# A change to a kernel

A Trainium2 kernel in raw Bass. Each change is traced through the code before it is run; then its result is given, and at the end why.

## The inputs

From the reference program:

~~~python
kernel_name = 'mk_flamingo_gated_d1_seqx_r8_3f3221'
~~~

The reference program's inputs, by name, type and shape:

~~~text
x: float32 [8, 256, 256]
ctx_2048: float32 [8, 1601, 256]
g_xattn: float32 [1]
g_ffn: float32 [1]
L0_xattn_ln_w: float32 [256]
L0_xattn_ln_b: float32 [256]
L0_xattn_wq: float32 [2048, 256]
L0_xattn_wq_scale: float32 []
L0_xattn_q_in_scale: float32 [256]
L0_xattn_wqx: float32 [2048, 256]
L0_xattn_wqx_scale: float32 []
L0_xattn_qx_in_scale: float32 [256]
L0_xattn_wk: float32 [1024, 256]
L0_xattn_wk_scale: float32 []
L0_xattn_k_in_scale: float32 [256]
L0_xattn_wv: float32 [1024, 256]
L0_xattn_wv_scale: float32 []
L0_xattn_v_in_scale: float32 [256]
L0_xattn_w_kv_x: float32 [2048, 256]
L0_xattn_qln_w: float32 [128]
L0_xattn_qln_b: float32 [128]
L0_xattn_kln_w: float32 [128]
L0_xattn_kln_b: float32 [128]
L0_xattn_qxln_w: float32 [128]
L0_xattn_qxln_b: float32 [128]
L0_xattn_kxln_w: float32 [128]
L0_xattn_kxln_b: float32 [128]
L0_xattn_wproj: float32 [256, 4096]
L0_xattn_proj_w_scale: float32 []
L0_xattn_proj_in_scale: float32 []
L0_xattn_proj_smooth: float32 [4096]
L0_ffn_router_w: float32 [8, 256]
L0_ffn_gate_up_proj: float32 [8, 256, 1024]
L0_ffn_down_proj: float32 [8, 512, 256]
L0_ffn_shared_gate_w: float32 [256, 512]
L0_ffn_shared_up_w: float32 [256, 512]
L0_ffn_shared_down_w: float32 [512, 256]
~~~

## The kernel

This version passes the check below. Parts that the changes do not touch are left out, as marked.

~~~python
from contextlib import ExitStack
import concourse.bass as bass
from concourse import mybir
ALU = mybir.AluOpType
ACT = mybir.ActivationFunctionType
AX_X = mybir.AxisListType.X
AX_XY = mybir.AxisListType.XY
F32 = mybir.dt.float32
F16 = mybir.dt.float16
BF16 = mybir.dt.bfloat16
U16 = mybir.dt.uint16
I32 = mybir.dt.int32
P = 128
B, S, H = 8, 256, 256
SC = 1601
G, HPG, D = 8, 2, 128
CK = H // P
ST = S // P
# ... lines 19 to 27 left out
E, I = 8, 512
FC = I // P
LEAD = 2
RING = 3
STEP_JOBS = {0: ["SP0", "KV0"], 1: ["SP1", "KV1"], 2: ["KV2", "KV3"], 3: ["KV4", "KV5"], 4: ["KV6", "OT"], 5: ["ST0"],
             6: ["ST1", "KT0"], 7: ["MS0"], 8: ["MS1", "KT1"], 9: ["MX0", "MX1"], 10: ["NS", "MX2", "MX3"],
# ... lines 34 to 37 left out
ROW_JOBS = G * (PREP_JOBS + 1) + 4
# ... lines 39 to 54 left out
class Jobs:
    def __init__(self, half, const):
        self.half, self.const = half, const
    def slot(self):
        return self.const % 2
    def released_before(self):
        return self.half + self.const // 2
    def ready(self):
        return self.half * 2 + (self.const + 1)
    def back(self, n):
        return Jobs(self.half, self.const - n)
    def step(self):
        self.const += 1
def plan(engine, fori):
    every = PREP_JOBS + 1
    engine.body(-1, G - 1, Jobs(0, 0), attend=False, phase_a=True, new_row=True, ot=False)
    at = PREP_JOBS + 2
    engine.body(0, 0, Jobs(0, at), ot=False)
    at += PREP_JOBS
    def rest(b, last):
        half = b * (ROW_JOBS // 2)
        engine.body(b, 1, Jobs(half, at))
        with fori(0, 2) as i:
            engine.body(b, i * 2 + 2, Jobs(half + i * every, at + every), parity=0, pair=i + 1)
            engine.body(b, i * 2 + 3, Jobs(half + i * every, at + 2 * every), parity=1, pair=i + 1)
        engine.body(b, 6, Jobs(half, at + 5 * every), phase_a=not last)
        engine.body(b, 7, Jobs(half, at + 6 * every + (0 if last else 2)), prep=not last, new_row=not last)
        return half, at + 7 * every + (0 if last else 2)
    with fori(0, B - 1) as b:
        half, n = rest(b, False)
        engine.body(b + 1, 0, Jobs(half, n), pj=True)
    half, n = rest(B - 1, True)
    engine.tail(B - 1, Jobs(half, n - PREP_JOBS))
NEWTON = 3
RSQRT_STEPS = 1 + 3 * NEWTON
def rsqrt(nc, out, v, t, wait):
    yield wait(nc.vector.tensor_scalar(out.bitcast(I32), v.bitcast(I32), -0.5, float(0x5F3759DF), ALU.mult, ALU.add))
    for _ in range(NEWTON):
# ... lines 93 to 96 left out
def moments(nc, stats, n, mean, rstd, tmp, eps, wait):
    me, mo, ve, vo = (stats[:, :, i] for i in (1, 4, 2, 5))
    nc.vector.tensor_tensor(tmp[0], me, mo, ALU.add)
    nc.vector.tensor_tensor(tmp[1], me, mo, ALU.subtract)
# ... lines 101 to 106 left out
def attention_block(nc, a, x1_dram, inv_smooth, slots):
    with ExitStack() as ctx:
        def sb(name, shape, dt):
            return ctx.enter_context(nc.sbuf_tensor(name, shape, dt))
        def sem(name):
            return ctx.enter_context(nc.semaphore(name))
# ... lines 113 to 154 left out
        with nc.sbuf_tensor("w_stage", [P, 4, WC], F32) as w_stage, \
                nc.sbuf_tensor("w_mean", [P, 2, G], F32) as w_mean, nc.sbuf_tensor("scale_in", [P, 4, H], F32) as scale_in, \
                nc.sbuf_tensor("smooth_in", [P, 2, G * 4 * D // P], F32) as smooth_in, nc.Block() as block:
            @block.sync
            def _(sp):
# ... lines 160 to 173 left out
            @block.scalar
            def _(act):
                seen = 0
                for n, (src, hi, lo) in enumerate(loads):
# ... lines 178 to 181 left out
                    nc.scalar.activation(hi, w_stage[:, n % 4, :], ACT.Copy).then_inc(w_hi, 1)
                act.wait_ge(small_loaded, 64)
                nc.scalar.activation(col("coef"), col("gate"), ACT.Tanh).then_inc(coef_step, 1)
            @block.vector
            def _(dve):
# ... lines 187 to 189 left out
                for n, (src, hi, lo) in enumerate(loads):
# ... lines 191 to 193 left out
                    else:
# ... lines 195 to 200 left out
                        nc.vector.tensor_tensor(k_cols, k_cols, w_mean[:, 1, :].unsqueeze(2).to_broadcast([P, G, D]), ALU.subtract)\
                            .then_inc(w_centered, 1)
                        dve.wait_ge(w_hi, seen_hi)
                        nc.vector.tensor_tensor(lo, w_stage[:, n % 4, :], hi, ALU.subtract).then_inc(w_part, 1)
# ... lines 205 to 217 left out
            @block.gpsimd
            def _(pool):
# ... lines 220 to 334 left out
        def order(steps, attend, phase_a):
            if attend or not phase_a:
                return steps
            return [sum(ROUND_JOBS.values(), [])] + [[n for n in names if n[:2] != "XA"] for names in steps]
        class PE(Body):
            def __init__(self, pe):
                self.pe, self.seen = pe, {}
            def start(self, jobs):
                if not (isinstance(jobs.half, int) and jobs.released_before() == 0):
                    self.pe.wait_ge(slot_free[jobs.slot()], jobs.released_before())
                return work[:, jobs.slot(), :]
            def job(self, name, jobs):
# ... lines 347 to 356 left out
                elif kind == "SP":
                    if j == 0 and self.new_row:
                        pe.wait_ge(*self.seen["XA1"])
                    for lo_col, n, t in ((0, 2 * D, 0), (2 * D, D, 1), (3 * D, D, 2), (4 * D, 2 * D, 3)):
                        for i in range(2 * CK):
                            src = (xq_hi, xq_lo)[i % 2]
                            last = nc.tensor.matmul(w[:, lo_col:lo_col + n], src[:, t, i // 2, j * P:(j + 1) * P],
                                                    w_self[:, i // 2, bass.ds(self.wg * GW + lo_col, n)],
                                                    start=(i == 0), stop=(i == 2 * CK - 1))
                elif kind == "KV":
                    pe.wait_ge(ctx_split, (self.row + 1) * CK)
                    t0, n = KV_TILES[j]
                    for t in range(t0, t0 + n):
                        r = rows_of(t)
                        o = w[0:r, (t - t0) * 2 * D:(t - t0 + 1) * 2 * D]
                        for i in range(3 * CK):
                            c, part = i // 3, i % 3
                            last = nc.tensor.matmul(o, (ctx_hi, ctx_hi, ctx_lo)[part][:, c, t * P:t * P + r],
                                                    (wkv_hi, wkv_lo, wkv_hi)[part][:, c, bass.ds(self.wg * 2 * D, 2 * D)],
                                                    start=(i == 0), stop=(i == 3 * CK - 1))
                elif kind == "ST":
# ... lines 378 to 380 left out
                elif kind == "KT":
# ... lines 382 to 386 left out
                elif kind == "MX":
# ... lines 388 to 393 left out
                elif kind == "MS":
# ... lines 395 to 399 left out
                elif kind in ("NS", "NC"):
# ... lines 401 to 405 left out
                elif kind == "OT":
# ... lines 407 to 410 left out
                elif kind == "PJ":
# ... lines 412 to 490 left out
        class ACTE(Body):
            def __init__(self, act):
                self.act = act
            def job(self, name, jobs):
# ... lines 495 to 500 left out
                if kind == "XA":
                    wb = w[:, 0:512].bitcast(BF16).rearrange("p (n s) -> p n s", s=S)
                    for i in range(4):
                        n = j * 4 + i
                        last = nc.scalar.activation(xq_hi[:, n // CK, n % CK, :], wb[:, i, :], ACT.Copy, scale=col("in_scale", n))
                    last.then_inc(xq_hi_done, 1)
                elif kind == "SP":
                    nc.scalar.activation(raw_self[:, j, :], w[:, 0:GW], ACT.Copy).then_inc(raw_self_done, 1)
                    nc.scalar.activation(v_hi[:, pp, j, 0:D], w[:, 3 * D:4 * D], ACT.Copy, scale=col("wv_s"))\
                        .then_inc(vself_hi_done, 1)
                elif kind == "KV":
# ... lines 512 to 514 left out
                    nc.scalar.activation(raw_k[0:r, t0:t0 + n, :], o[:, :, 0:D], ACT.Copy)
                    nc.scalar.activation(v_hi[0:r, pp, ST + t0:ST + t0 + n, 0:D], o[:, :, D:2 * D], ACT.Copy).then_inc(kv_evac, 1)
# ... lines 517 to 522 left out
                elif kind == "ST":
# ... lines 524 to 530 left out
                elif kind == "KT":
# ... lines 532 to 537 left out
                elif kind in ("NS", "NC"):
                    at = Q if kind == "NC" else 0
                    nc.scalar.activation(neg_max[:, pp, at:at + Q], w[0:1, 0:Q], ACT.Copy).then_inc(free, 1)
                elif kind == "OT":
                    self.out_turned(w, free)
                jobs.step()
            def split_ctx(self, c):
                self.act.wait_ge(ctx_loaded, self.b * (16 * CK) + 16 * (CK + c + 1))
                nc.scalar.activation(ctx_hi[:, c, :], ctx_in[:], ACT.Copy).then_inc(ctx_hi_done, 1)
            def out_turned(self, w, free):
                g = self.cat_g
                nc.scalar.activation(catT[:, bass.ds(g * 4, 4), :].rearrange("p c s -> p (c s)"), w.bitcast(BF16)[:, 0:1024],
                                     ACT.Copy).then_inc(free, 1)
# ... lines 551 to 588 left out
        class DVE(Body):
# ... lines 590 to 596 left out
            def norm_tokens(self):
# ... lines 598 to 604 left out
                for rnd in range(2):
# ... lines 606 to 608 left out
                    for i, _ in enumerate(moments(nc, x_stats[:], H, x_mean[:], x_rstd[:], [x_tmp[:, i] for i in range(4)],
# ... lines 610 to 612 left out
                    for st in range(ST):
                        last = nc.vector.tensor_scalar(xt[:, st, :], xt[:, st, :], x_mean[:, st:st + 1], x_rstd[:, st:st + 1],
                                                       ALU.subtract, ALU.mult)
# ... lines 616 to 636 left out
            def job(self, name, jobs):
# ... lines 638 to 641 left out
                if kind == "XA":
                    wb = w[:, 0:512].bitcast(BF16).rearrange("p (n s) -> p n s", s=S)
                    dve.wait_ge(xq_hi_done, (self.b + 1) * 2 + (j + 1))
                    for i in range(4):
                        n = j * 4 + i
                        last = nc.vector.scalar_tensor_tensor(
                            out=xq_lo[:, n // CK, n % CK, :], in0=wb[:, i, :], scalar=col("in_scale", n),
                            in1=xq_hi[:, n // CK, n % CK, :], op0=ALU.mult, op1=ALU.subtract)
                    last.then_inc(free, 1)
                elif kind == "SP":
                    dve.wait_ge(vself_hi_done, self.pr * ST + j + 1)
                    nc.vector.scalar_tensor_tensor(out=v_lo[:, pp, j, :], in0=w[:, 3 * D:4 * D], scalar=col("wv_s"),
                                                   in1=v_hi[:, pp, j, 0:D], op0=ALU.mult, op1=ALU.subtract).then_inc(free, 1)
                    for i, c in enumerate((0, 1, 2, 4, 5)):
                        last = nc.vector.bn_stats(stats[:, j * 5 + i, :], raw_self[:, j, c * P:(c + 1) * P])
                elif kind == "KV":
# ... lines 658 to 661 left out
                    nc.vector.tensor_tensor(v_lo[0:r, pp, ST + t0:ST + t0 + n, :], o[:, :, D:2 * D],
                                            v_hi[0:r, pp, ST + t0:ST + t0 + n, 0:D], ALU.subtract).then_inc(free, 1)
                    for t in range(t0, t0 + n):
                        last = nc.vector.bn_stats(stats[0:r, 10 + t, :], raw_k[0:r, t, :])
                    if j == len(KV_TILES) - 1:
                        for _ in self.norms(last, 1):
# ... lines 668 to 670 left out
                    if j in NORM_JOBS:
                        for _ in range(8):
                            next(self.chain, None)
                elif kind == "ST":
# ... lines 675 to 678 left out
                    nc.vector.tensor_tensor(selfT_lo[:, pp, :, tokens], selfT_f[:, :, tokens], selfT_hi[:, pp, :, tokens],
                                            ALU.subtract).then_inc(selfT_lo_done, 1)
                elif kind == "KT":
# ... lines 682 to 685 left out
                    if j == 1:
                        dve.wait_ge(kxT_hi_done, self.pr * 2 + 2)
                        nc.vector.tensor_tensor(kxT_lo[:, pp, c0:c0 + n], kxT_f[:, c0:c0 + n], kxT_hi[:, pp, c0:c0 + n],
                                                ALU.subtract).then_inc(kxT_lo_done, 1)
                elif kind == "MX":
# ... lines 691 to 695 left out
                elif kind == "MS":
# ... lines 697 to 702 left out
                elif kind == "PJ":
# ... lines 704 to 709 left out
            def norms(self, last, half):
                lo, hi = ((0, 10 + KT_TILES[0][1]), (10 + KT_TILES[0][1], 10 + CT))[half]
                dve, base = self.dve, self.pr * STAT_STEPS + half * (STAT_STEPS // 2)
# ... lines 713 to 722 left out
            def norm_self(self, last):
# ... lines 724 to 726 left out
                for i, c in enumerate((0, 1, 2, 4, 5)):
                    o = raw_self[:, 0, c * P:(c + 1) * P]
                    ins = nc.vector.tensor_scalar(o, o, mean[:, i:i + 1], rstd[:, i:i + 1], ALU.subtract, ALU.mult)
# ... lines 730 to 737 left out
            def low(self, k, ahead=0):
                r = P if k < ST else rows_of(k - ST)
                self.dve.wait_ge(exp_done, (self.pr if ahead else self.at) * NT + (k + 1 + EXP_CREDIT))
                nc.vector.tensor_tensor(p_lo[0:r, k % RING, :], p_f[0:r, k % RING, :], p_hi[0:r, k % RING, :], ALU.subtract)\
# ... lines 742 to 765 left out
            def split_ctx(self, c):
                self.dve.wait_ge(ctx_hi_done, self.b * CK + (CK + c + 1))
                nc.vector.tensor_tensor(ctx_lo[:, c, :], ctx_in[:], ctx_hi[:, c, :], ALU.subtract).then_inc(ctx_split, 1)
            def body(self, b, g, jobs, attend=True, prep=True, ot=True, phase_a=False, new_row=False, pj=False, parity=None, pair=None):
# ... lines 770 to 774 left out
                if not attend:
                    for _ in tokens:
# ... lines 777 to 815 left out
        class Pool(Body):
# ... lines 817 to 821 left out
            def round_difference(self, dst, n, summed, done):
                self.pool.wait_ge(summed, n + 1)
                nc.gpsimd.tensor_tensor(dst, q_sum[:], q_mag[:], ALU.subtract).then_inc(done, 1)
# ... lines 825 to 830 left out
            def body(self, b, g, jobs, attend=True, prep=True, ot=True, phase_a=False, new_row=False, pj=False, parity=None, pair=None):
# ... lines 832 to 837 left out
                for k, names in enumerate(steps):
                    if attend and k % 2 == 0 and k + 1 < NT:
# ... lines 840 to 842 left out
                        nc.gpsimd.tensor_tensor(p_lo[0:r, m % RING, :], p_f[0:r, m % RING, :], p_hi[0:r, m % RING, :],
                                                ALU.subtract).then_inc(plo_pool, 1)
                    if prep and k in NORM_TILES:
                        t0, t1 = NORM_TILES[k][0], sum(NORM_TILES[k])
                        half = int(t0 > 0)
                        pool.wait_ge(stat_step, self.pr * STAT_STEPS + (half + 1) * (STAT_STEPS // 2))
# ... lines 849 to 859 left out
                    for name in names:
                        if name == "KT0":
# ... lines 862 to 865 left out
                            nc.gpsimd.tensor_tensor(kxT_lo[:, self.pp, c0:c0 + n], kxT_f[:, c0:c0 + n],
                                                    kxT_hi[:, self.pp, c0:c0 + n], ALU.subtract).then_inc(kxT_lo_done, 1)
# ... lines 868 to 872 left out
        class SP(Body):
            def __init__(self, sp):
                self.sp = sp
            def load_chunk(self, row, c):
                self.sp.dma_start(ctx_in[:], a["ctxT"][bass.ds(row, 1), c * P:(c + 1) * P, :].rearrange("a p n -> p (a n)"))\
                    .then_inc(ctx_loaded, 16)
            def load_tokens(self, row, to, done):
                self.sp.dma_start(to[:], a["x"][bass.ds(row, 1)].rearrange("a (t p) n -> p (a t) n", p=P)).then_inc(done, 16)
            def body(self, b, g, jobs, attend=True, prep=True, ot=True, phase_a=False, new_row=False, pj=False, parity=None, pair=None):
# ... lines 882 to 897 left out
                if prep:
# ... lines 899 to 901 left out
                    sp.dma_start(smooth[:, self.pp, :], inv_smooth[bass.ds(gp, 1), :].partition_broadcast(P).rearrange("p a n -> p (a n)"))\
                        .then_inc(smooth_loaded[self.pp], 16)
                if pj:
                    names = sum(body_jobs(attend, prep, ot, phase_a, pj), [])
                    self.residual(b - 1, Jobs(jobs.half, jobs.const + names.index("PJ1")))
            def residual(self, row, pj1):
# ... lines 908 to 911 left out
                sp.dma_start(x1_dram[bass.ds(row, 1)].rearrange("a (t p) n -> p (a t) n", p=P), x_res[:]).then_inc(x1_stored, 16)
            def tail(self, b, jobs):
                self.residual(b, Jobs(jobs.half, jobs.const + 2))
        with nc.Block() as block:
            @block.sync
            def _(sp):
# ... lines 918 to 923 left out
            @block.tensor
            def _(pe):
                pe.wait_ge(init_done, 2)
                plan(PE(pe), pe.Fori)
            @block.scalar
            def _(act):
                act.wait_ge(init_done, 2)
                plan(ACTE(act), act.Fori)
            @block.vector
            def _(dve):
# ... lines 934 to 943 left out
            @block.gpsimd
            def _(pool):
                plan(Pool(pool), pool.Fori)
TG = 4
NG = B * ST // TG
TOK = TG * P
TT = B * ST
U = E + 1
NB = TT + E - 1
# ... lines 953 to 955 left out
SHARED_FIRST = 3
STEPS = [("shared", r, c) for r in range(SHARED_FIRST) for c in range(FC)] + [("block", j, 0) for j in range(NB)]\
    + [("shared", r, c) for r in range(SHARED_FIRST, NG) for c in range(FC)]
NS = len(STEPS)
def experts_block(nc, a, x1, x_slots, y_slots, out):
    with ExitStack() as ctx:
        def sb(name, shape, dt):
            return ctx.enter_context(nc.sbuf_tensor(name, shape, dt))
        def sem(name):
            return ctx.enter_context(nc.semaphore(name))
        ident = sb("e_ident", [P, P], F32)
        before = sb("e_before", [P, P], BF16)
        every = sb("e_every", [P, P], BF16)
        gu_hi = sb("gu_hi", [P, CK, U * 2 * I], F16)
        gu_lo = sb("gu_lo", [P, CK, U * 2 * I], F16)
        dn_hi = sb("dn_hi", [P, FC, U * H], F16)
        dn_lo = sb("dn_lo", [P, FC, U * H], F16)
# ... lines 973 to 986 left out
        bT_hi = sb("e_bT_hi", [P, 2, CK, P], F16)
        bT_lo = sb("e_bT_lo", [P, 2, CK, P], F16)
        yb = sb("e_yb", [P, 2, H], F32)
        silu = sb("e_silu", [P, 2, TOK], F32)
        h_f = sb("e_h_f", [P, 2, TOK], F32)
        h_hi = sb("e_h_hi", [P, 2, TOK], F16)
        h_lo = sb("e_h_lo", [P, 2, TOK], F16)
# ... lines 994 to 1017 left out
        gu = ctx.enter_context(nc.psum_tensor("gu", [P, 2, 2, TOK], F32))
# ... lines 1019 to 1027 left out
        router_hi_done = sem("e_router_hi")
        router_done = sem("e_router_done")
        gate_done = sem("e_gate_done")
        x_loaded = [sem(f"e_x{r}_loaded") for r in range(NG)]
        norm_step = sem("e_norm_step")
        normed = sem("e_normed")
        turned = sem("e_turned")
        xT_hi_done = sem("e_xT_hi_done")
        xT_done = sem("e_xT_done")
        logits_done = sem("e_logits_done")
        route_step = sem("e_route_step")
        sig_done = sem("e_sig_done")
        hot_done = sem("e_hot_done")
        ranked = sem("e_ranked")
        expert_done = sem("e_expert_done")
        slot_done = sem("e_slot_done")
        xr_done = sem("e_xr_done")
        scattered = sem("e_scattered")
        xb_loaded = [sem(f"e_xb{i}_loaded") for i in range(3)]
        b_turned = sem("e_b_turned")
        bT_hi_done = sem("e_bT_hi_done")
        bT_done = sem("e_bT_done")
        gu_done = sem("e_gu_done")
        silu_done = sem("e_silu_done")
# ... lines 1052 to 1057 stand in the diff
        yb_stored = [sem("e_yb0_stored"), sem("e_yb1_stored")]
        gathered = [sem(f"e_gathered{r}") for r in range(NG)]
        y_added = sem("e_y_added")
        stored = sem("e_stored")
        NORM_STEPS = 1 + MOMENT_STEPS + 1
        DVE_PARTS = tuple(n for n in range(WP, PARTS) if n % 3 == 0)
        def lo_before(n):
            dve = sum(1 for m in DVE_PARTS if m < n)
            return n - dve, dve
        def staged(n):
            s = stage[:, n % STAGE, :]
            return s if n % WP < CK else s.rearrange("p (c n) -> p c n", c=FC)
        def part(n):
            u, i = n // WP, n % WP
# ... lines 1072 to 1077 stand in the diff
            if dve:
                engine.wait_ge(w_lo_dve, dve)
        with nc.Block() as block:
            @block.sync
            def _(sp):
                def load_part(n):
                    u, i = n // WP, n % WP
                    if n >= STAGE:
                        wait_parts(sp, n - STAGE + 1)
                    if i < CK:
                        src = a["w_gu"][u, i * P:(i + 1) * P, :]
                    else:
                        src = a["w_dn"][u].rearrange("(c p) n -> p c n", p=P)
                    sp.dma_start(staged(n), src).then_inc(w_loaded[n % STAGE], 16)
                for r in range(NG):
                    sp.dma_start(xs[:, r * TG:(r + 1) * TG], x1[r * (TG // ST):(r + 1) * (TG // ST)]
                                 .rearrange("b (t p) n -> p (b t) n", p=P)).then_inc(x_loaded[r], 16)
                    if r == 0:
                        for n in range(WP):
                            load_part(n)
                        sp.dma_start(router[:], a["router"].rearrange("(c p) e -> p c e", p=P)).then_inc(small_loaded, 16)
                        sp.dma_start(gate[:, 0:1], a["g_ffn"].partition_broadcast(P)).then_inc(small_loaded, 16)
                for n in range(WP, PARTS):
                    load_part(n)
# ... lines 1102 to 1114 left out
                for r in range(NG):
                    if r < SHARED_FIRST:
                        sp.wait_ge(y_added, r + 1)
                    else:
                        sp.wait_ge(group_taken, r + 1)
                    sp.dma_start(out[r * (TG // ST):(r + 1) * (TG // ST)].rearrange("b (t p) n -> p (b t) n", p=P),
                                 xs[:, r * TG:(r + 1) * TG]).then_inc(stored, 16)
                sp.wait_ge(stored, 16 * NG)
            @block.tensor
            def _(pe):
                def turn_group(r):
                    pe.wait_ge(normed, r + 1)
                    if r >= 1:
                        pe.wait_ge(xT_done, r)
                    for t in range(TG):
                        for k in range(CK):
                            last = nc.tensor.transpose(turn[:, k, t * P:(t + 1) * P], xn[:, r * TG + t, k * P:(k + 1) * P], ident[:])
                    last.then_inc(turned, 1)
                def turn_block(j):
                    pe.wait_ge(xb_loaded[j % 3], 16 * (j // 3 + 1))
                    if j >= 2:
                        pe.wait_ge(bT_done, j - 1)
                    for k in range(CK):
                        last = nc.tensor.transpose(turn[:, j % 2, k * P:(k + 1) * P], xb[:, j % 3, k * P:(k + 1) * P], ident[:])
# ... lines 1139 to 1146 stand in the diff
                        if s == 0:
                            pe.wait_ge(w_lo_pool, CK)
                        for half in range(2):
                            for i in range(3 * CK):
                                k, p = i // 3, i % 3
                                o = half * I + c * P
                                last = nc.tensor.matmul(gu[:, s % 2, half, :], (gu_hi, gu_lo, gu_hi)[p][:, k, o:o + P],
                                                        (xT_hi, xT_hi, xT_lo)[p][:, k, n * TOK:(n + 1) * TOK],
                                                        start=(i == 0), stop=(i == 3 * CK - 1))
                    else:
                        if n == 0:
                            wait_parts(pe, PARTS)
# ... lines 1159 to 1175 stand in the diff
                                pe.wait_ge(w_lo_pool, WP)
                            elif n < SHARED_FIRST:
                                pe.wait_ge(group_taken, n)
                            else:
                                pe.wait_ge(group_taken, n)
                                pe.wait_ge(y_taken, NB)
                        for t in range(TG):
                            for i in range(3):
                                last = nc.tensor.matmul(acc[:, t, :], (h_hi, h_hi, h_lo)[i][:, s % 2, t * P:(t + 1) * P],
                                                        (dn_hi, dn_lo, dn_hi)[i][:, c, 0:H],
                                                        start=(c == 0 and i == 0 and t % 2 == 0),
                                                        stop=(c == FC - 1 and i == 2), skip_group_check=True)
                    else:
                        if n < 2:
                            pe.wait_ge(group_taken, SHARED_FIRST)
                        else:
                            pe.wait_ge(y_taken, n - 1)
                        e = self_expert[n]
                        for m in range(FC):
                            for i in range(3):
                                last = nc.tensor.matmul(acc[:, (n % 2) * 2, :], (h_hi, h_hi, h_lo)[i][:, s % 2, m * P:(m + 1) * P],
                                                        (dn_hi, dn_lo, dn_hi)[i][:, m, bass.ds(e * H, H)],
                                                        start=(m == 0 and i == 0), stop=(m == FC - 1 and i == 2))
                    last.then_inc(down_done, 1)
                def logits():
                    pe.wait_ge(xT_done, NG)
# ... lines 1202 to 1211 left out
                    flat = hot[:].rearrange("p t e -> p (t e)")
                    nc.tensor.matmul(turn[:, 1, 0:TT * E], before[:], flat, start=True, stop=False, skip_group_check=True)
                    for t in range(TT - 1):
                        o = turn[:, 1, (t + 1) * E:TT * E].rearrange("p (t e) -> p t e", e=E)
                        nc.tensor.matmul(o, every[:], hot[:, t:t + 1, :].to_broadcast([P, TT - 1 - t, E]),
                                         start=False, stop=(t == TT - 2), skip_group_check=True)
                    nc.tensor.matmul(turn[:, 1, TT * E:2 * TT * E], every[:], flat, start=False, stop=True, skip_group_check=True)\
                        .then_inc(ranked, 1)
                self_expert = {}
                def load_expert(j):
                    if j == 0:
                        pe.wait_ge(expert_done, 1)
                    self_expert[j] = pe.value_load(expert[0:1, j:j + 1], min_val=0, max_val=E)
                pe.wait_ge(tables_made, 1)
                turn_group(0)
                gate_up(0)
                turn_group(1)
                gate_up(1)
                turn_group(2)
                for s in range(NS):
                    if s == 1:
                        turn_group(3)
                    if s == 2:
                        logits()
# ... lines 1236 to 1241 stand in the diff
                            if STEPS[ahead][1] == 0:
                                turn_block(0)
# ... lines 1244 to 1250 stand in the diff
                    act.wait_ge(w_loaded[n % STAGE], 16 * (n // STAGE + 1))
                    nc.scalar.activation(part(n)[0], staged(n), ACT.Copy).then_inc(w_hi, 1)
                def turned_hi(r):
                    act.wait_ge(turned, r + 1)
                    nc.scalar.activation(xT_hi[:, :, r * TOK:(r + 1) * TOK], turn[:], ACT.Copy).then_inc(xT_hi_done, 1)
                def block_hi(j):
                    act.wait_ge(b_turned, j + 1)
                    nc.scalar.activation(bT_hi[:, j % 2], turn[:, j % 2, 0:CK * P].rearrange("p (k n) -> p k n", k=CK), ACT.Copy)\
                        .then_inc(bT_hi_done, 1)
                def gate_silu(s):
                    act.wait_ge(gu_done, s + 1)
                    if s >= 2:
# ... lines 1263 to 1272 stand in the diff
                    if j >= 2:
                        act.wait_ge(yb_stored[j % 2], 16 * (j // 2))
                    nc.scalar.activation(yb[:, j % 2, :], acc[:, (j % 2) * 2, :], ACT.Copy, scale=gate[:, 1:2]).then_inc(y_taken, 1)
                for n in range(WP):
                    split_hi(n)
                act.wait_ge(small_loaded, 32)
                nc.scalar.activation(router_hi[:], router[:], ACT.Copy).then_inc(router_hi_done, 1)
                nc.scalar.activation(gate[:, 1:2], gate[:, 0:1], ACT.Tanh).then_inc(gate_done, 1)
                turned_hi(0)
                n = WP
                for s in range(NS):
                    if s < 3:
                        turned_hi(s + 1)
                    gate_silu(s)
                    if s == 3:
                        act.wait_ge(logits_done, 1)
                        act.wait_ge(route_step, 1)
                        nc.scalar.activation(sig[:], top[:], ACT.Tanh, scale=0.5).then_inc(sig_done, 1)
                    for _ in range(3):
                        if n < PARTS and s >= 1:
                            split_hi(n)
# ... lines 1294 to 1308 stand in the diff
                    dve.wait_ge(w_hi, n + 1)
                    hi, lo = part(n)
                    nc.vector.tensor_tensor(lo, staged(n), hi, ALU.subtract).then_inc(w_lo_dve, 1)
                n_norm = [0]
                def norm_wait(ins):
                    n_norm[0] += 1
                    ins.then_inc(norm_step, 1)
                    dve.wait_ge(norm_step, n_norm[0])
                def norm(r):
                    t0, t1 = r * TG, (r + 1) * TG
                    dve.wait_ge(x_loaded[r], 16)
                    for t in range(t0, t1):
                        last = nc.vector.bn_stats(stats[:, t, :], xs[:, t, :])
                    norm_wait(last)
                    for _ in moments(nc, stats[:, t0:t1], H, mean[:, t0:t1], rstd[:, t0:t1], [tmp[:, i, t0:t1] for i in range(4)],
                                     eps[:, t0:t1], norm_wait):
                        pass
                    for t in range(t0, t1):
                        last = nc.vector.tensor_scalar(xn[:, t, :], xs[:, t, :], mean[:, t:t + 1], rstd[:, t:t + 1],
                                                       ALU.subtract, ALU.mult)
                    last.then_inc(normed, 1)
                def turned_lo(r):
                    dve.wait_ge(xT_hi_done, r + 1)
                    nc.vector.tensor_tensor(xT_lo[:, :, r * TOK:(r + 1) * TOK], turn[:], xT_hi[:, :, r * TOK:(r + 1) * TOK],
                                            ALU.subtract).then_inc(xT_done, 1)
                def block_lo(j):
                    dve.wait_ge(bT_hi_done, j + 1)
                    nc.vector.tensor_tensor(bT_lo[:, j % 2], turn[:, j % 2, 0:CK * P].rearrange("p (k n) -> p k n", k=CK),
                                            bT_hi[:, j % 2], ALU.subtract).then_inc(bT_done, 1)
# ... lines 1338 to 1345 stand in the diff
                        dve.wait_ge(gate_done, 1)
                    if r == NG - 1:
                        dve.wait_ge(y_added, NG)
                    x = xs[:, r * TG:(r + 1) * TG]
                    ins = nc.vector.scalar_tensor_tensor(out=x, in0=acc[:], scalar=gate[:, 1:2], in1=x, op0=ALU.mult, op1=ALU.add)
                    ins.then_inc(group_taken, 1)
                def add_routed(r):
                    dve.wait_ge(gathered[r], 16 * TG)
                    if r < SHARED_FIRST:
                        dve.wait_ge(group_taken, r + 1)
                    x = xs[:, r * TG:(r + 1) * TG]
                    nc.vector.tensor_tensor(x, x, xn[:, r * TG:(r + 1) * TG], ALU.add).then_inc(y_added, 1)
                m = [0]
                def route(ins):
                    m[0] += 1
                    ins.then_inc(route_step, 1)
                    dve.wait_ge(route_step, m[0])
                over_e = [P, TT, E]
                def choose():
                    lg = turn[:, 0, 0:TT * E].rearrange("p (t e) -> p t e", e=E)
                    dve.wait_ge(logits_done, 1)
                    route(nc.vector.tensor_reduce(top[:], lg, AX_X, ALU.max))
                    route(nc.vector.tensor_tensor(cand[:], lg, top[:].unsqueeze(2).to_broadcast(over_e), ALU.is_equal))
                    dve.wait_ge(tables_made, 1)
# ... lines 1370 to 1378 left out
                def assign():
# ... lines 1380 to 1387 left out
                    route(nc.vector.tensor_tensor(begin[:], end[:], used[:], ALU.subtract))
# ... lines 1389 to 1394 left out
                    route(nc.vector.tensor_tensor(past[:], end[0:1].unsqueeze(1).to_broadcast([1, NB, E]), number[:], ALU.is_le))
                    route(nc.vector.tensor_reduce(expert_f[:], past[:], AX_X, ALU.add))
                    nc.vector.tensor_scalar(expert[:], expert_f[:], float(E - 1), 1.0, ALU.min, ALU.add).then_inc(expert_done, 1)
                norm_wait(nc.vector.memset(eps[:], EPS))
                norm(0)
                norm(1)
                turned_lo(0)
                norm(2)
                dve.wait_ge(router_hi_done, 1)
                nc.vector.tensor_tensor(router_lo[:], router[:], router_hi[:], ALU.subtract).then_inc(router_done, 1)
                parts = list(DVE_PARTS)
                for s in range(NS):
                    if s < 3:
                        if s == 1:
                            norm(3)
                        turned_lo(s + 1)
                    hidden(s)
                    if s == 3:
                        choose()
                        scaled(0, 4)
                    if s == 4:
                        scaled(4, 10)
                    if s == 5:
                        scaled(10, TT)
# ... lines 1419 to 1424 stand in the diff
                        block_lo(0)
                    if ahead < NS and STEPS[ahead][0] == "block" and STEPS[ahead][1] + 1 < NB:
# ... lines 1427 to 1434 stand in the diff
                def split_lo(n):
                    pool.wait_ge(w_hi, n + 1)
                    hi, lo = part(n)
                    nc.gpsimd.tensor_tensor(lo, staged(n), hi, ALU.subtract).then_inc(w_lo_pool, 1)
                def hidden_lo(s):
                    pool.wait_ge(h_hi_done, s + 1)
                    nc.gpsimd.tensor_tensor(h_lo[:, s % 2, :], h_f[:, s % 2, :], h_hi[:, s % 2, :], ALU.subtract).then_inc(h_split, 1)
                nc.gpsimd.memset(ident[:], 0.0).then_inc(table_step, 1)
                nc.gpsimd.memset(before[:], 1.0).then_inc(table_step, 1)
                nc.gpsimd.memset(every[:], 1.0)
                nc.gpsimd.memset(upto[:], 0.0).then_inc(table_step, 1)
                for e in range(E):
                    nc.gpsimd.memset(order[:, :, e:e + 1], float(e - E))
                for t in range(TT):
                    nc.gpsimd.memset(fill[:, :, t:t + 1], float(t * P))
                for j in range(NB):
                    nc.gpsimd.memset(number[:, j, :], float(j))
                pool.wait_ge(table_step, 3)
                for e in range(E):
                    nc.gpsimd.memset(upto[:, e, 0:e + 1], 1.0)
                nc.gpsimd.affine_select(out=before[:], in_=before[:], compare_op=ALU.is_gt, fill=0.0, base=0,
                                        pattern=[[1, P]], channel_multiplier=-1)
                nc.gpsimd.affine_select(out=ident[:], in_=ident[:], compare_op=ALU.not_equal, fill=1.0, base=0,
                                        pattern=[[-1, P]], channel_multiplier=1).then_inc(tables_made, 1)
                parts = [n for n in range(PARTS) if n not in DVE_PARTS]
# ... lines 1460 to 1466 stand in the diff
                    if s == 6:
                        pool.wait_ge(slot_done, 1)
                        for t in range(TT):
                            pool.wait_ge(xr_done, t + 1)
                            nc.gpsimd.indirect_dma_start(out=x_slots, out_offset=bass.IndirectOffsetOnAxis(ap=slot[:, t:t + 1], axis=0),
                                                         in_=xn[:, t, :], in_offset=None).then_inc(scattered, 16)
                    if s == NS - FC:
                        pool.wait_ge(yb_stored[0], 16 * ((NB + 1) // 2))
                        pool.wait_ge(yb_stored[1], 16 * (NB // 2))
                        for t in range(TT):
                            nc.gpsimd.indirect_dma_start(out=xn[:, t, :], out_offset=None, in_=y_slots,
                                                         in_offset=bass.IndirectOffsetOnAxis(ap=slot[:, t:t + 1], axis=0))\
                                .then_inc(gathered[t // TG], 16)
def program(nc, a, out):
    inv_smooth = nc.dram_tensor("inv_smooth", (G, 4 * D), F32, kind="Internal").ap()
    x1 = nc.dram_tensor("x1", (B, S, H), F32, kind="Internal").ap()
    x_slots = nc.dram_tensor("x_slots", (NB * P, H), F32, kind="Internal").ap()
    y_slots = nc.dram_tensor("y_slots", (NB * P, H), F32, kind="Internal").ap()
    attention_block(nc, a, x1, inv_smooth, x_slots)
    experts_block(nc, a, x1, x_slots, y_slots, out)
_IN_SCALES = ["L0_xattn_q_in_scale", "L0_xattn_k_in_scale", "L0_xattn_v_in_scale", "L0_xattn_qx_in_scale"]
def kernel(**inputs):
    import numpy as np
    import concourse.bacc as bacc
# ... lines 1491 to 1527 left out
~~~

## The check

Each version is built for the chip and then run in the instruction-level simulator with its race detector on. The run must end, and the outputs must be finite and agree with the reference within bounds. A version can fail by a data race, a semaphore race, a deadlock, NaN or inf, wrong values, a read of memory that it has not written, or a refusal by the build. The simulator fills memory that was never written with NaN and refuses most reads of bytes that still belong to an earlier tile.

## Change 1, to the kernel above

~~~diff
--- before.py
+++ after.py
@@ -1052,6 +1052,8 @@
         h_made = sem("e_h_made")
         h_hi_done = sem("e_h_hi_done")
         h_split = sem("e_h_split")
+        hT_done = sem("e_hT_done")
+        b_split = sem("e_b_split")
         down_done = sem("e_down_done")
         group_taken = sem("e_group_taken")
         y_taken = sem("e_y_taken")
@@ -1072,6 +1074,12 @@
             if i < CK:
                 return tuple(w[:, i, u * (2 * I):(u + 1) * (2 * I)] for w in (gu_hi, gu_lo))
             return tuple(w[:, :, u * H:(u + 1) * H] for w in (dn_hi, dn_lo))
+        shared_before = [sum(1 for kind, _, _ in STEPS[:s] if kind == "shared") for s in range(NS + 1)]
+        def wait_split(engine, s):
+            if STEPS[s][0] == "shared":
+                engine.wait_ge(h_split, shared_before[s] + 1)
+            else:
+                engine.wait_ge(b_split, STEPS[s][1] + 1)
         def wait_parts(engine, n):
             pool, dve = lo_before(n)
             engine.wait_ge(w_lo_pool, pool)
@@ -1139,8 +1147,10 @@
                     last.then_inc(b_turned, 1)
                 def gate_up(s):
                     kind, n, c = STEPS[s]
-                    if s >= 2:
+                    if s >= 2 and STEPS[s - 2][0] == "shared":
                         pe.wait_ge(h_made, s - 1)
+                    elif s >= 2:
+                        pe.wait_ge(b_split, STEPS[s - 2][1] + 1)
                     if kind == "shared":
                         if c == 0:
                             pe.wait_ge(xT_done, n + 1)
@@ -1159,17 +1169,20 @@
                         e = self_expert[n]
                         pe.wait_ge(bT_done, n + 1)
                         for half in range(2):
-                            for m in range(FC):
-                                for i in range(3 * CK):
-                                    k, p = i // 3, i % 3
-                                    last = nc.tensor.matmul(gu[:, s % 2, half, m * P:(m + 1) * P],
-                                                            (gu_hi, gu_lo, gu_hi)[p][:, k, bass.ds(e * (2 * I) + (half * I + m * P), P)],
-                                                            (bT_hi, bT_hi, bT_lo)[p][:, n % 2, k, :],
-                                                            start=(i == 0), stop=(i == 3 * CK - 1))
+                            for i in range(3 * CK):
+                                k, p = i // 3, i % 3
+                                last = nc.tensor.matmul(gu[:, s % 2, half, :], (bT_hi, bT_hi, bT_lo)[p][:, n % 2, k, :],
+                                                        (gu_hi, gu_lo, gu_hi)[p][:, k, bass.ds(e * (2 * I) + half * I, I)],
+                                                        start=(i == 0), stop=(i == 3 * CK - 1))
                     last.then_inc(gu_done, 1)
+                def turn_hidden(s):
+                    pe.wait_ge(h_made, s + 1)
+                    for m in range(FC):
+                        last = nc.tensor.transpose(gu[:, s % 2, 0, m * P:(m + 1) * P], h_f[:, s % 2, m * P:(m + 1) * P], ident[:])
+                    last.then_inc(hT_done, 1)
                 def down(s):
                     kind, n, c = STEPS[s]
-                    pe.wait_ge(h_split, s + 1)
+                    wait_split(pe, s)
                     if kind == "shared":
                         if c == 0:
                             if s == 0:
@@ -1236,6 +1249,10 @@
                     if s == 5:
                         ranks()
                     ahead = s + 2
+                    if STEPS[s][0] == "block":
+                        turn_hidden(s)
+                    if s >= 1 and STEPS[s - 1][0] == "block":
+                        down(s - 1)
                     if ahead < NS:
                         if STEPS[ahead][0] == "block":
                             load_expert(STEPS[ahead][1])
@@ -1244,7 +1261,8 @@
                         gate_up(ahead)
                         if STEPS[ahead][0] == "block" and STEPS[ahead][1] + 1 < NB:
                             turn_block(STEPS[ahead][1] + 1)
-                    down(s)
+                    if STEPS[s][0] == "shared":
+                        down(s)
             @block.scalar
             def _(act):
                 def split_hi(n):
@@ -1263,10 +1281,14 @@
                         act.wait_ge(h_made, s - 1)
                     nc.scalar.activation(silu[:, s % 2, :], gu[:, s % 2, 0, :], ACT.Silu).then_inc(silu_done, 1)
                 def hidden_hi(s):
-                    act.wait_ge(h_made, s + 1)
                     if s >= 2:
                         act.wait_ge(down_done, s - 1)
-                    nc.scalar.activation(h_hi[:, s % 2, :], h_f[:, s % 2, :], ACT.Copy).then_inc(h_hi_done, 1)
+                    if STEPS[s][0] == "shared":
+                        act.wait_ge(h_made, s + 1)
+                        nc.scalar.activation(h_hi[:, s % 2, :], h_f[:, s % 2, :], ACT.Copy).then_inc(h_hi_done, 1)
+                    else:
+                        act.wait_ge(hT_done, STEPS[s][1] + 1)
+                        nc.scalar.activation(h_hi[:, s % 2, :], gu[:, s % 2, 0, :], ACT.Copy).then_inc(h_hi_done, 1)
                 def take_block(s):
                     j = STEPS[s][1]
                     act.wait_ge(down_done, s + 1)
@@ -1294,15 +1316,15 @@
                             n += 1
                     kind, j, c = STEPS[s]
                     ahead = s + 2
+                    if s >= 2 and STEPS[s - 2][0] == "block":
+                        if s == 2 + SHARED_FIRST * FC:
+                            act.wait_ge(gate_done, 1)
+                        take_block(s - 2)
+                    hidden_hi(s)
                     if ahead < NS and STEPS[ahead][0] == "block" and STEPS[ahead][1] == 0:
                         block_hi(0)
                     if ahead < NS and STEPS[ahead][0] == "block" and STEPS[ahead][1] + 1 < NB:
                         block_hi(STEPS[ahead][1] + 1)
-                    hidden_hi(s)
-                    if s >= 1 and STEPS[s - 1][0] == "block":
-                        if s == 1 + SHARED_FIRST * FC:
-                            act.wait_ge(gate_done, 1)
-                        take_block(s - 1)
             @block.vector
             def _(dve):
                 def split_lo(n):
@@ -1338,8 +1360,11 @@
                 def hidden(s):
                     dve.wait_ge(silu_done, s + 1)
                     if s >= 2:
-                        dve.wait_ge(h_split, s - 1)
+                        wait_split(dve, s - 2)
                     nc.vector.tensor_tensor(h_f[:, s % 2, :], silu[:, s % 2, :], gu[:, s % 2, 1, :], ALU.mult).then_inc(h_made, 1)
+                def hidden_lo(s):
+                    dve.wait_ge(h_hi_done, s + 1)
+                    nc.vector.tensor_tensor(h_lo[:, s % 2, :], gu[:, s % 2, 0, :], h_hi[:, s % 2, :], ALU.subtract).then_inc(b_split, 1)
                 def take_group(r, s):
                     dve.wait_ge(down_done, s + 1)
                     if r == 0:
@@ -1419,6 +1444,8 @@
                         assign()
                     if s >= 2 and parts:
                         split_lo(parts.pop(0))
+                    if STEPS[s][0] == "block":
+                        hidden_lo(s)
                     ahead = s + 2
                     if ahead < NS and STEPS[ahead][0] == "block" and STEPS[ahead][1] == 0:
                         assert not parts
@@ -1427,8 +1454,8 @@
                         block_lo(STEPS[ahead][1] + 1)
                     if s >= 1 and STEPS[s - 1][0] == "shared" and STEPS[s - 1][2] == FC - 1:
                         take_group(STEPS[s - 1][1], s - 1)
-                    if STEPS[s][0] == "shared" and STEPS[s][1] == NG - 1:
-                        add_routed(STEPS[s][2])
+                for r in range(NG):
+                    add_routed(r)
                 take_group(NG - 1, NS - 1)
             @block.gpsimd
             def _(pool):
@@ -1460,7 +1487,8 @@
                 for _ in range(WP):
                     split_lo(parts.pop(0))
                 for s in range(NS):
-                    hidden_lo(s)
+                    if STEPS[s][0] == "shared":
+                        hidden_lo(s)
                     for _ in range(2):
                         if parts and s >= 1:
                             split_lo(parts.pop(0))
~~~

### Trace

1. The diff, hunk by hunk.
- Two semaphores, `hT_done` and `b_split`.
- `shared_before` and `wait_split`: `h_split` now counts shared steps only, `b_split` counts block steps.
- `gate_up(s)`: a new guard on `gu[:, s % 2]`; block operands are swapped, giving a [token, I] layout.
- `turn_hidden`: four transposes of `h_f` into `gu[:, s % 2, 0]`. `down` uses `wait_split`.
- PE loop: `turn_hidden(s)` and `down(s - 1)` come before `gate_up(ahead)`; only shared steps do `down(s)` at the end.
- ACT: block `hidden_hi` reads `gu` instead of `h_f`; `take_block(s - 2)` and `hidden_hi` move ahead of `block_hi`.
- DVE: `hidden` uses `wait_split`; a new `hidden_lo`; `add_routed` moves after the loop.
- Pool: `hidden_lo` for shared steps only.

2. Constants: TT=16, NB=23, NG=4, FC=4, CK=2, TOK=I=512. Steps 0–11 are shared, 12–34 are blocks 0–22, 35–38 are shared group 3, and NS=39.

3. Are the swapped operands legal and right? Stationary is `bT_*[:, n % 2, k, :]`, [128, 128]; moving is `gu_*[:, k, bass.ds(e * 1024 + half * 512, 512)]`. The output `gu[:, s % 2, half, :]` is 512 fp32, one bank of 2 KiB. With e ≤ 8 the last column is 8·1024+1024=9216=U·2I, in bounds. The sum over i=0..5 pairs hi·hi, hi·lo, lo·hi for k=0 and k=1, with `start` only at i=0. Rows are tokens and columns are hidden units.

4. Does the layout come back for `down`? `h_f[:, s % 2, m * P:(m + 1) * P]` is [token, unit of m]; its transpose is [unit, token] at columns m·128. `down` takes `h_hi[:, s % 2, m * P:(m + 1) * P]` as stationary with contraction over units, and `dn[:, m, ...]` carries the same units. The shapes agree. The four fp32 transposes share one bank, which the Trainium skill's PSUM page allows because nothing accumulates there. `ident` is fp32, made under `tables_made`, which PE waits for at its start.

5. Can the transposes overwrite live data? They write `gu` half 0 after `h_made >= s + 1`. `h_made` of s follows `silu_done` of s, so ACT has read half 0 and DVE has read half 1. `last.then_inc(hT_done, 1)` sits on the last transpose, and the TensorE page says matmuls complete in program order, so one increment covers all four.

6. Same-bank readers: ACT copies half 0 after `hT_done`, then DVE `hidden_lo` waits `h_hi_done >= s + 1`. They are ordered, not concurrent. The next PE write of that bank is `gate_up(s + 2)`, which for a block s waits `b_split >= j + 1`. For s+2=12 and 13 the predecessors 10, 11 are shared and `h_made` suffices, since their hi/lo work reads `h_f`. For 35 and 36 the predecessors are blocks 21, 22: values 22 and 23. No PSUM conflict results.

7. DVE `hidden_lo` operands: one PSUM fp32 input, one SBUF fp16 input, SBUF fp16 output. Only one input is in PSUM, so the two-PSUM-input warning does not apply.

8. Buffer reuse of `h_f`, `h_hi`, `h_lo`. `hidden(12)` waits `h_split >= 11` (shared_before[10]=10). `hidden(14)` waits `b_split >= 1`, which implies the transposes of step 12 ended. `hidden(37)` waits `h_split >= shared_before[35]+1 = 13`, and Pool's 13th increment is step 35. `hidden(38)` waits 14. `h_hi[s % 2]` waits `down_done >= s - 1`; `h_lo`, on either writer, follows `h_hi_done` and so inherits that. The hand-over from DVE step 33 to Pool step 35 is ordered through `down(33)`.

9. Is the `down_done` order still by step? `down(11)` at PE trip 11; trip 12 does none; trip 13 does `down(12)`; trip 34 does `down(33)`; trip 35 does `down(34)` then `down(35)`. The counts 1..39 stay in step order, so the waits of `take_block`, `take_group` and `hidden_hi` mean what they meant.

10. Deadlock, first block trip. PE 12: `turn_hidden(12)` needs DVE `hidden(12)`, which needs `silu` of 12 from `gate_up(12)` at PE trip 10. `gate_up(14)` needs `b_split` 1, from DVE 12, from ACT `hidden_hi(12)`, which needs `hT_done` 1 and `down_done` 11, that is `down(10)`. ACT's `block_hi(3)` comes after `hidden_hi(12)`, so it does not stand in front. Would the old ACT order have blocked? Yes, and the move removes it: `turn_block(3)` is behind `gate_up(14)`.

11. Trip 13: `down(12)` needs `group_taken` 3. DVE does `take_group(2, 11)` at the end of trip 12, after `hidden_lo(12)`; `turn_hidden(13)` needs the later `hidden(13)`, so this has already gone by. Middle trip s=20: PE `down(19)`, block 7, needs `y_taken` 6 (blocks 0–5, the last being step 17), taken at ACT 19 after `down(17)` at PE 18. No cycle.

12. Output stores: `take_block(j)` needs `yb_stored` of j−2, and the SP lines 1102–1114 are left out. Could SP's order tie a load of `xb` to a store now one trip later? `turn_block(j)` runs at PE trip 9+j for j ≥ 1. In the old code `block_hi(j)` preceded `take_block` of block j−4 in ACT trip 9+j, so a load j could safely follow only store j−5 or earlier. Now block j−5 (step 7+j) is taken at ACT trip 9+j, ahead of `block_hi(j)`, and its `down` is at PE trip 8+j. The same order stays feasible. In the other direction, `take_block(j)` could rely on turns up to j+4 before, and PE trip 13+j still reaches that without ACT trip 14+j. The left-out order cannot be read, but the bounds match.

13. The end: PE 35 `down(34)` then `gate_up(37)` on `h_made` 36, then `down(35)` on `h_split` 13 and `y_taken` 23. ACT takes block 22 at trip 36, after `gate_silu(36)`, whose `gate_up` is at PE 34. Pool trip 35 does `hidden_lo(35)` before waiting for all `yb` stores, so PE is not starved of `h_split` 13; 14 follows the gathers, which depend only on stores of blocks.

14. `add_routed(0..3)` after the loop waits `gathered[r]`; `take_group(3, 38)` comes later and waits `y_added` 4. `group_taken` 1–3 are met by trip 12. SP's output stores wait the same counts. `gate_done` is waited at s=14, the first `take_block`.

15. Semaphores: `h_split` is raised only by Pool, `b_split` only by DVE, `hT_done` only by PE, each monotone. `self_expert` values: at trip s three are live, as before, since `down(s - 1)` precedes `load_expert`. Could padded rows spoil a block through `turn_hidden`? `turn_block` already sends every row of `xb` on to `block_hi` and `gate_up`, so non-finite padding would already matter before `turn_hidden`. The fill itself is in left-out lines.

16. Weighing: no fault is found in layout, ordering or operand legality. The riskiest new access is PE overwriting `gu[:, s % 2, 0]` with transposes and then with `gate_up(s + 2)`; it is closed by `pe.wait_ge(h_made, s + 1)` and `pe.wait_ge(b_split, STEPS[s - 2][1] + 1)`. The remaining doubt is the unseen SP order. The forecast is that the version should pass.

Verdict before the run: it passes the check (chance of passing: 90 in 100).

### Result

The version passed the check. It also gave the right result on a Trainium2 chip.

## Why change 1 passed

A near version deadlocked:

~~~text
DeadlockException: Deadlock detected!
simulate(): machine quiescent with 10 timeline(s) still parked — deadlock:
  Core 0: ACT waits for PE, PE waits for DVE, DVE waits for ACT.
  The program has branches, so an instruction said to be still to come may never run.
  Core 0: ACT is stuck at I-17625 (Activation, kernel.py:1276): e_b_turned (Sem196) is 3 and must be >= 4. PE I-15025 (Matmult, kernel.py:1146) would add 1, but comes 23 instructions after I-14977, where PE is stuck; 19 more instructions would add to it.
[cut]
~~~

From that version to this one:

~~~diff
--- before.py
+++ after.py
@@ -1317,13 +1317,13 @@
                     kind, j, c = STEPS[s]
                     ahead = s + 2
+                    if s >= 2 and STEPS[s - 2][0] == "block":
+                        if s == 2 + SHARED_FIRST * FC:
+                            act.wait_ge(gate_done, 1)
+                        take_block(s - 2)
+                    hidden_hi(s)
                     if ahead < NS and STEPS[ahead][0] == "block" and STEPS[ahead][1] == 0:
                         block_hi(0)
                     if ahead < NS and STEPS[ahead][0] == "block" and STEPS[ahead][1] + 1 < NB:
                         block_hi(STEPS[ahead][1] + 1)
-                    hidden_hi(s)
-                    if s >= 2 and STEPS[s - 2][0] == "block":
-                        if s == 2 + SHARED_FIRST * FC:
-                            act.wait_ge(gate_done, 1)
-                        take_block(s - 2)
             @block.vector
             def _(dve):
@@ -1445,4 +1445,6 @@
                     if s >= 2 and parts:
                         split_lo(parts.pop(0))
+                    if STEPS[s][0] == "block":
+                        hidden_lo(s)
                     ahead = s + 2
                     if ahead < NS and STEPS[ahead][0] == "block" and STEPS[ahead][1] == 0:
@@ -1451,10 +1453,8 @@
                     if ahead < NS and STEPS[ahead][0] == "block" and STEPS[ahead][1] + 1 < NB:
                         block_lo(STEPS[ahead][1] + 1)
-                    if STEPS[s][0] == "block":
-                        hidden_lo(s)
                     if s >= 1 and STEPS[s - 1][0] == "shared" and STEPS[s - 1][2] == FC - 1:
                         take_group(STEPS[s - 1][1], s - 1)
-                    if STEPS[s][0] == "shared" and STEPS[s][1] == NG - 1:
-                        add_routed(STEPS[s][2])
+                for r in range(NG):
+                    add_routed(r)
                 take_group(NG - 1, NS - 1)
             @block.gpsimd
~~~

The easiest place to break was the first block trip, s = 12. There `gate_up(14)` reuses bank `gu[:, 0, 0, :]`, so PE waits for `b_split` 1, and `turn_block(3)` stands behind it on PE. `b_split` 1 comes from DVE `hidden_lo(12)`, which waits for ACT `hidden_hi(12)`. The rule comes from the code: neither queue may place work on `turn_block(3)` before those two.

The near version did, on ACT and on DVE. `block_hi(3)` preceded `hidden_hi(12)`, and `block_lo(3)` preceded `hidden_lo(12)`. The message shows ACT short of `e_b_turned` 4 at 3, which is turns 0, 1 and 2; the 19 further adds are turns 4 to 22. PE's own wait is cut off; likely it is `b_split` in `gate_up(14)`. This version issues `hidden_hi(s)` before `block_hi` and `hidden_lo(s)` before `block_lo`.

A second cycle lay in the near version's tail, not run. `add_routed(0)` at DVE trip 35 needs the gathers, which need block 22 stored. ACT's `take_block(34)` stood after `hidden_hi(36)`, which needs DVE's later `hidden(36)`. Here `take_block(s - 2)` comes first, and `add_routed` follows the loop.

The trace in hindsight. The forecast was right. Step 10 decided it: it follows `gate_up(14)` to `b_split` 1, to `hidden_hi(12)`, and says the old ACT order would have blocked, the wait that the message later names. It leaves out the DVE half, `block_lo(3)` before `hidden_lo(12)`. Step 14 does not say why `add_routed` moved, though step 13 follows the block 22 store. Step 12 rested on the left-out SP lines and step 15 on the left-out fill; the pass settles the SP order and the finite values for this check.

To carry over. When a PSUM bank's reuse newly waits on a later consumer, check on each consuming engine's queue that this consumer is issued before any work that needs what the waiting engine produces only after that wait.
